# A change to a kernel

A Trainium2 kernel in raw Bass. Each change is traced through the code before it is run; then its result is given, and at the end why.

## The inputs

From the reference program:

~~~python
kernel_name = 'mk_adaln_ffn_d2_seqx_r8_a4c9dd'
~~~

The reference program's inputs, by name, type and shape:

~~~text
x: float32 [128, 32, 512]
itok_B_78_3631: int32 [128]
itok_B_3_7: int32 [128]
L0_cond_log_dt: float32 [32]
L0_cond_C: float32 [32, 64, 2]
L0_cond_log_A_real: float32 [32, 64]
L0_cond_A_imag: float32 [32, 64]
L0_cond_D: float32 [32]
L0_ffn_base_w: float32 [512, 512]
L0_ffn_base_b: float32 [512]
L0_ffn_A: float32 [64, 512]
L0_ffn_B: float32 [16, 512, 64]
L0_ffn_router_w: float32 [16, 512]
L1_cond_weight: float32 [8, 512, 512]
L1_ffn_weight: float32 [512, 512]
L1_ffn_bias: float32 [512]
L1_ffn_centroids: float32 [64, 512]
L1_ffn_assignments: int32 [512]
~~~

## The kernel

This version passes the check below. Parts that the changes do not touch are left out, as marked.

~~~python
import math
from contextlib import ExitStack
import concourse.bass as bass
from concourse import mybir
P = 128
B, H, L = 128, 32, 512
LB = L // P
NM = 64
E, R = 16, 64
NP = E * R // P
AR = R + E
IDS = 8
C = 64
GH = 4
NG = H // GH
# ... lines 16 to 23 stand in the diff
SCALING = 0.5
# ... lines 25 to 31 stand in the diff
F32R = mybir.dt.float32r
I32 = mybir.dt.int32
U32 = mybir.dt.uint32
ALU = mybir.AluOpType
ACT = mybir.ActivationFunctionType
AX = mybir.AxisListType.X
def build(nc, x, lengths, adapter_ids, log_dt, ssm_c, log_a_real, a_imag, ssm_d, base_w, base_b,
          lora_a, lora_b, router_w, cond_w, ffn_w, ffn_bias, centroids, assignments, out):
    ctx = ExitStack()
    def sem(name):
        return ctx.enter_context(nc.semaphore(name))
    def alloc(stack, name, shape, dt=F32):
        return stack.enter_context(nc.sbuf_tensor(name, shape, dt))
    k_dram = nc.dram_tensor("k_rev", (2, H, KPITCH), F32, kind="Internal").ap()
    x1_dram = nc.dram_tensor("x1_sorted", (B * H, L), F32, kind="Internal").ap()
    with ctx:
        ident = alloc(ctx, "ident", [P, P])
        tile_id = alloc(ctx, "tile_adapter", [1, NTD], I32)
        tile_src = alloc(ctx, "tile_of_part", [1, NTD], I32)
        sort_row = alloc(ctx, "sorted_row", [P, H], U32)
        sort_now = alloc(ctx, "sorted_row_of_group", [P, GH], U32)
# ... lines 53 to 61 stand in the diff
        xg = [alloc(l0, f"x_group_{n}", [P, GH, L]) for n in range(2)]
        arw = [alloc(l0, f"a_router_{n}", [P, LB, AR], F32R) for n in ("hi", "lo")]
        sk = [alloc(l0, f"hankel_{n}", [P, 2, L], F32R) for n in range(GH)]
# ... lines 65 to 94 left out
        def carve(cols, parts=P):
# ... lines 96 to 139 left out
        count = carve(IDS)
# ... lines 141 to 155 left out
        row_f = carve(NTD)
        row_pad = carve(NTD)
        l0.close()
# ... lines 159 to 193 stand in the diff
        def bank(name):
            return ctx.enter_context(nc.psum_tensor(name, [P, 512], F32))
        acc = [bank(f"acc{i}") for i in range(GH)]
        wb = [bank(f"work{i}") for i in range(2)]
        bb = [bank(f"bcast{i}") for i in range(2)]
# ... lines 199 to 205 left out
        s_cst = sem("pool_constants_ready")
# ... lines 207 to 210 left out
        s_dn = sem("dve_layer1_chain")
# ... lines 212 to 218 left out
        t_rdy = sem("slot_tables_ready")
# ... lines 220 to 233 left out
        s_whi = sem("weights_hi")
        s_wlo = sem("weights_lo")
# ... lines 236 to 258 left out
        a_done = sem("head_accumulated")
        xb_rdy = sem("x_plus_bias")
        x1_rdy = sem("x1_ready")
# ... lines 262 to 267 stand in the diff
        m_hi = sem("merged_hi")
        m_lo = sem("merged_lo")
        ct_mm = sem("merged_cT_in_psum")
        ct_ev = sem("merged_cT_evacuated")
        mc_ps = sem("merged_c_in_psum")
        mc_hi = sem("merged_c_hi")
# ... lines 274 to 285 stand in the diff
        cnt_ps = sem("hit_counts_in_psum")
        cs_rdy = sem("cluster_sel_ready")
        rs_ps = sem("row_sel_in_psum")
        s_rl = [sem(f"rows_loaded_{n}") for n in range(RB)]
        xe_ps = sem("x1T_in_psum")
        xe_hi = sem("x1T_hi")
        xe_lo = sem("x1T_lo")
# ... lines 293 to 299 left out
        def weight_out(k, part):
            if k < NP:
                return bw[part][:, k, :]
            if k < NP + LB:
                return w0[part][:, k - NP, :]
            if k < NWT:
# ... lines 306 to 312 stand in the diff
        class Chain:
            def __init__(self, eng, s, base=0):
                self.eng, self.s, self.base, self.n = eng, s, base, 0
                self.others = {}
            def after(self, ins, other=None):
                if other is not None:
                    self.others[other.name] = self.others.get(other.name, 0) + 1
                    ins.then_inc(other, 1)
                    self.eng.wait_ge(other, self.others[other.name])
                    return
                self.n += 1
                ins.then_inc(self.s, 1)
                self.eng.wait_ge(self.s, self.base + self.n)
# ... lines 326 to 333 left out
        def _(sp):
# ... lines 335 to 346 left out
            sp.dma_start(w_id[:, :, :], base_w.rearrange("(a p) l -> p a l", p=P)).then_inc(s_w0l, 16)
# ... lines 348 to 351 left out
            sp.wait_ge(s_cst, 1)
            sp.dma_start(d_add[FA - 1:FA, :], ssm_d.rearrange("(a h) -> a h", a=1)).then_inc(s_db, 16)
            sp.dma_start(b0_bc[:, :], bass.AP(base_b.tensor, 0, [[0, P], [1, L]])).then_inc(s_db, 16)
            for i in range(GH):
                load_x(sp, 1, i, 1)
            cw = cond_w.rearrange("e (a p) k -> e p a k", p=P)
            sp.wait_ge(s_rev, 4)
            sp.dma_start(w_id[:, :, :], ffn_w.rearrange("(a p) o -> p a o", p=P)).then_inc(s_fwl, 16)
            sp.dma_start(cent_raw, centroids).then_inc(s_fwl, 16)
            sp.wait_ge(s_klo, 1)
            for n in range(2):
                dst = bass.AP(k_dram.tensor, n * H * KPITCH, [[FB, FA], [KPITCH, H], [1, FB]])
                sp.dma_start(dst, k_split[n].bitcast(F32)).then_inc(s_kst, 16)
                dst0 = bass.AP(k_dram.tensor, n * H * KPITCH + L, [[KPITCH, H], [1, P]])
                sp.dma_start(dst0, k_zero).then_inc(s_kst, 16)
            sp.wait_ge(s_kst, 64)
# ... lines 368 to 374 stand in the diff
                    load_hankel(sp, g, i)
            with sp.Fori(0, (NG - 2) // XB) as t:
                for n in range(XB):
                    g = XB * t + n
                    hankels(g + 1)
                    sp.wait_ge(sn_rdy, g + 1)
# ... lines 381 to 418 stand in the diff
        def _(pool):
            g = nc.gpsimd
            pool.sem_inc(o_rdy, RB)
# ... lines 422 to 425 left out
            chain.after(g.affine_select(out=low, in_=low, compare_op=ALU.is_ge, fill=0.0, base=-1, pattern=[[-1, B]],
                            channel_multiplier=1), s_sort)
            chain.after(g.memset(one_s, 1.0), s_sort)
            chain.after(g.memset(tri8, 1.0))
            chain.after(g.affine_select(out=tri8, in_=tri8, compare_op=ALU.is_ge, fill=0.0, base=-1,
                            pattern=[[1, IDS], [-1, IDS]], channel_multiplier=0), s_sort)
            chain.after(g.memset(ident[:, :], 0.0))
            chain.after(g.affine_select(out=ident[:, :], in_=ident[:, :], compare_op=ALU.not_equal, fill=1.0, base=0,
                            pattern=[[-1, P]], channel_multiplier=1), s_id)
# ... lines 435 to 437 left out
            chain.after(g.affine_select(out=quad, in_=quad, compare_op=ALU.is_equal, fill=0.0, base=0,
                            pattern=[[1, TB], [-1, TB], [0, H]], channel_multiplier=0), s_sort)
# ... lines 440 to 444 left out
            chain.after(g.memset(phase_off[0:NM, :], 0.25), s_cst)
            chain.after(g.memset(phase_off[NM:P, :], 0.0), s_cst)
            chain.after(g.iota(bval, [[-1, FB]], base=FB - 1, channel_multiplier=0, **imprecise), s_cst)
# ... lines 448 to 456 stand in the diff
                g.tensor_copy(w_rev[:, a, :].rearrange("p (k q) -> p k q", q=P),
                              w_id[:, a, :].rearrange("p (k q) -> p k q", q=P)[:, :, ::-1]).then_inc(s_rev, 1)
# ... lines 459 to 464 left out
            for part in range(2):
                chain.after(g.affine_select(out=sv, in_=sv, compare_op=ALU.not_equal, fill=1.0, base=-E * part,
                                            pattern=[[-2, NP], [-1, 2], [0, R]], channel_multiplier=1))
            chain.after(g.tensor_copy(sel[:, :, :], sel32), s_cst)
            def y_low(h, i):
                pool.wait_ge(y_hi, h + 1)
                g.tensor_tensor(yT[1][:, :, i, :], y32[i % 2][:, :, :], yT[0][:, :, i, :].bitcast(F32),
                                ALU.subtract).then_inc(y_lo, 1)
            def x_bias(h, n, i):
                pool.wait_ge(u_ps, h + 1)
                g.tensor_tensor(xg[n][:, i, :], xg[n][:, i, :], b0_bc[:, :], ALU.add).then_inc(xb_rdy, 1)
# ... lines 476 to 496 left out
            def group(gr, n, stores):
# ... lines 498 to 505 left out
                for i in range(1, GH):
# ... lines 507 to 509 left out
                    if i == 1 and not first:
                        pool.wait_ge(x1_st[(n - 1) % XB], 16 * GH * stores)
# ... lines 512 to 518 left out
            with pool.Fori(0, (NG - 2) // XB) as t:
                for n in range(XB):
                    group(XB * t + n + 1, (n + 1) % XB, t + 1)
# ... lines 522 to 529 stand in the diff
                if not (isinstance(stores, int) and stores == 0):
                    pool.wait_ge(s_out[n], 16 * stores)
                g.tensor_copy(row_now[n][:, :], slot_row[:, bass.ds(t, 1)]).then_inc(row_rdy, 1)
            def finish(t, n, loads):
                pool.wait_ge(ft_sel, t + 1)
                pool.wait_ge(s_rl[n], 16 * loads)
                pool.wait_ge(row_rdy, t + 1)
                g.tensor_tensor(outt[n], dsel[n][:, :], rows[n], ALU.add).then_inc(o_rdy, 1)
# ... lines 538 to 553 left out
        def _(act):
# ... lines 555 to 572 left out
            for k in range(NWT):
                act.wait_ge(s_wps, k + 1)
                cols = LB * AR if k == NWT - 1 else L
# ... lines 576 to 587 stand in the diff
                    act.wait_ge(y_ps, h - 1)
                a.activation(uT[i % 2][0][:, :, :], wb[0][:, :], ACT.Copy).then_inc(u_hi, 1)
            def y_high(h, i, first=False):
# ... lines 591 to 593 left out
                a.activation(yT[0][:, :, i, :], y32[i % 2][:, :, :], ACT.Copy).then_inc(y_hi, 1)
            def ar_evac(gr):
                act.wait_ge(ar_ps, gr + 1)
                a.activation(lgT[:, :], wb[0][R:AR, :], ACT.Copy).then_inc(ar_ev, 1)
                a.activation(res[0:R, :], wb[0][0:R, :], ACT.Copy).then_inc(ar_ev, 1)
            def g_high(gr, j):
# ... lines 600 to 602 left out
                a.activation(gT[j % 2][0][:, :], g32[j % 2][:, :], ACT.Copy).then_inc(g_hi, 1)
# ... lines 604 to 611 left out
            def group(gr, last):
                nxt = GH * gr + GH
# ... lines 614 to 620 left out
                a.activation(cTs[:, :], bb[1][0:2 * E, :], ACT.Copy).then_inc(ct_sb, 1)
                g_high(gr, 0)
                g_high(gr, 1)
                for i in range(1, GH):
                    if not last:
                        y_high(nxt + i, i)
# ... lines 627 to 686 stand in the diff
            for t in range(NT // RB * RB + 1, NT):
                x_high(t, t % 2, xe_ps, xe_hi)
        @block.vector
        def _(dve):
# ... lines 691 to 696 stand in the diff
            chain = Chain(dve, s_dve)
            dve.wait_ge(s_ids, 32)
# ... lines 699 to 835 left out
            def weight_low(k, cols):
                dve.wait_ge(s_whi, k + 1)
                v.tensor_tensor(weight_out(k, 1), weight_in_psum(k, cols), weight_out(k, 0).bitcast(F32),
                                ALU.subtract).then_inc(s_wlo, 1)
# ... lines 840 to 866 left out
            def routing(gr):
# ... lines 868 to 899 left out
                v.tensor_tensor(cst[:, :, E:2 * E], rcomb[:, :, :], cst[:, :, 0:E], ALU.subtract).then_inc(c_rdy, 1)
                assert ch.n == ROUTE, ch.n
            u_low(0, 0)
            for i in range(GH):
                if i + 1 < GH:
# ... lines 905 to 915 stand in the diff
                if not last:
                    u_low(nxt, 0)
# ... lines 918 to 921 left out
                for i in range(1, GH):
                    if not last:
                        y_mask(nxt + i, i)
# ... lines 925 to 936 stand in the diff
                    v.tensor_tensor(xg[n][:, i, :], acc[i][:, :], xg[n][:, i, :], ALU.add).then_inc(x1_rdy, 1)
            group(0, 0, False)
            with dve.Fori(0, (NG - 2) // XB) as t:
# ... lines 940 to 978 stand in the diff
                elif part == 1:
                    dve.wait_ge(dt_exp, st + 1)
                    ch.after(v.reduce_sum(dsum[:, :], dexp[:, :, :], AX))
                    ch.after(v.scalar_tensor_tensor(dthr[:, :], dsum[:, :], 0.01, slot_off[:, bass.ds(TD * st, TD)],
                                                    ALU.mult, ALU.add))
                elif part == 2:
                    ch.after(v.tensor_tensor(hits[:, :, :], dexp[:, :, :], per_tile(dthr[:, :]), ALU.is_gt))
# ... lines 986 to 1018 stand in the diff
                v.tensor_tensor(dense[n % 2][:, :], acc[n][:, :], b1_bc[:, :], ALU.add).then_inc(ft_ev, 1)
                dve.wait_ge(ft_ev, t + RB + 1)
# ... lines 1021 to 1028 stand in the diff
            for t in range(NT // RB * RB, NT):
                if t + 1 < NT:
                    x_low(t + 1, (t + 1) % 2, xe_hi, xe_lo)
                select(t, t % RB)
        @block.tensor
        def _(pe):
            mm = nc.tensor.matmul
            pe.wait_ge(s_sort, 3)
            pe.wait_ge(t_mat, 1)
            mm(wb[0][:, 0:IDS], one_s, oh8, start=True, stop=True).then_inc(t_cnt, 1)
# ... lines 1039 to 1123 left out
            def gates(gr, j):
                if j >= 2:
                    pe.wait_ge(g_mul, NP * gr + j - 1)
                mm(bb[j % 2][:, :], sel[:, j, :], cTs[:, :], start=True, stop=True).then_inc(bc_ps, 1)
            def experts(gr, j):
                pe.wait_ge(g_lo, NP * gr + j + 1)
                for i in range(GH):
# ... lines 1131 to 1133 left out
                    if j == NP - 1:
                        last.then_inc(a_done, 1)
                if j < NP - 1:
                    last.then_inc(d_done, 1)
            pe.wait_ge(t_rdy, 5)
            u_transpose(0, 0, 0, 1)
            for i in range(GH):
# ... lines 1141 to 1145 left out
                    pe.wait_ge(y_ms, i)
                y_conv(i, i, 1)
                weight(NWT + i)
# ... lines 1149 to 1155 stand in the diff
                base(gr, 1)
                if not last:
                    u_transpose(nxt, 0, n2, loads)
# ... lines 1159 to 1170 left out
                for i in range(1, GH):
                    if not last:
                        pe.wait_ge(y_ms, nxt + i)
# ... lines 1174 to 1184 left out
            group(0, 0, False, 1)
            with pe.Fori(0, (NG - 2) // XB) as t:
# ... lines 1187 to 1260 stand in the diff
                steps = [(a, b, k) for a, b in ((0, 0), (0, 1), (1, 0)) for k in range(LB)]
                for s in steps:
                    a, b, k = s
                    m = mm(acc[n][:, :], xts[n % 2][a][:, k, :],
# ... lines 1265 to 1273 stand in the diff
                dense_tile(t, t % RB, t // RB + 1)
_INS = ["x", "itok_B_78_3631", "itok_B_3_7", "L0_cond_log_dt", "L0_cond_C", "L0_cond_log_A_real", "L0_cond_A_imag",
        "L0_cond_D", "L0_ffn_base_w", "L0_ffn_base_b", "L0_ffn_A", "L0_ffn_B", "L0_ffn_router_w",
# ... lines 1277 to 1296 left out
~~~

## The check

Each version is built for the chip and then run in the instruction-level simulator with its race detector on. The run must end, and the outputs must be finite and agree with the reference within bounds. A version can fail by a data race, a semaphore race, a deadlock, NaN or inf, wrong values, a read of memory that it has not written, or a refusal by the build. The simulator fills memory that was never written with NaN and refuses most reads of bytes that still belong to an earlier tile. The race detector takes semaphore waits and drains, with what follows from them, as order. Queue order serves between TensorE's matmuls and transposes, except in the row-tile case below; on another engine it does not order a compute instruction's write after an earlier compute instruction's read, whatever the distance. It also counts as data races, when nothing orders them, two engines on one PSUM bank and 32-partition quadrant, reads included; two matmuls from different row tiles of one tiling mode into one bank and quadrant; and two Pool instructions in which different Q7 cores both read or both write the same 16 partitions, the cores being counted from each operand's start partition. A wait on an engine's compute instruction covers its earlier compute instructions. Most reads of SBUF or PSUM bytes last written under another tensor's name are refused, padding included.

## Change 1, to the kernel above

~~~diff
--- before.py
+++ after.py
@@ -16,8 +16,9 @@
 XB = 3
 TB = 4
 NT = B // TB + IDS - 1
-TD = 4
-NTD = -(-NT // (2 * TD)) * 2 * TD
+TD = 5
+TK = 3
+NTD = TD * IDS
 RB = 4
 FA, FB = 16, 32
 KPITCH = L + P
@@ -25,7 +26,6 @@
 MAGIC = 1.5 * 2.0 ** 23
 TURN = 6.283185
 ROUTE = 24
-NS = NTD // TD
 DOTS = 6
 NWT = LB + 1 + NP
 F32 = mybir.dt.float32
@@ -53,9 +53,7 @@
         slot_off = alloc(ctx, "slot_threshold_added", [P, NTD])
         slot_row = alloc(ctx, "slot_out_row", [P, NTD], U32)
         w_id = alloc(ctx, "cond_w", [P, LB, L])
-        ctb = alloc(ctx, "merged_cT", [P, L])
-        cent_raw = ctb[0:C, :]
-        twin = alloc(ctx, "twin_identity", [P, C])
+        ctb0 = alloc(ctx, "merged_cT_0", [C, L])
         l0 = ExitStack()
         bw = [alloc(l0, f"lora_b_{n}", [P, NP, L], F32R) for n in ("hi", "lo")]
         w0 = [alloc(l0, f"base_w_{n}", [P, LB, L], F32R) for n in ("hi", "lo")]
@@ -159,35 +157,46 @@
         l1 = ExitStack()
         mw = [alloc(l1, f"merged_w_{n}", [P, IDS, LB, L], F32R) for n in ("hi", "lo")]
         mc = alloc(l1, "merged_c", [P, IDS, LB, 2 * C], F32R)
-        l1b = ExitStack()
-        w_sp = [[alloc(l1b, f"cond_w_{m}_{n}", [P, LB, L], F32R) for m in ("hi", "lo")] for n in (1, 0)]
-        w_sp = w_sp[::-1]
-        f_w = [alloc(l1b, f"ffn_wT_{n}", [P, LB, L], F32R) for n in ("hi", "lo")]
-        f_c = alloc(l1b, "centroidsT", [P, LB, 2 * C], F32R)
-        l1b.close()
+        raws = ExitStack()
+        raw_late = alloc(raws, "cond_w_raw_3", [P, LB, L])
+        raw_a = alloc(raws, "cond_w_raw_1", [P, LB, L])
+        alloc(raws, "ffn_w_and_centroids_here", [P, 2 * LB * L + LB * C])
+        raw_b = alloc(raws, "cond_w_raw_2", [P, LB, L])
+        alloc(raws, "two_rows_here", [P, 2 * L])
+        ctb = [ctb0, alloc(raws, "merged_cT_1", [C, L])]
+        cent_raw = ctb[0][:, :]
+        raws.close()
+        raw = [w_id, raw_a, raw_b, raw_late]
+        fold = ExitStack()
+        w_sp = [alloc(fold, f"cond_w_{m}", [P, LB, L], F32R) for m in ("hi", "lo")]
+        f_w = [alloc(fold, f"ffn_wT_{n}", [P, LB, L], F32R) for n in ("hi", "lo")]
+        f_c = alloc(fold, "centroidsT", [P, LB, C])
+        xts = [[alloc(fold, f"x1T_{m}_{n}", [P, LB, P], F32R) for m in ("hi", "lo")] for n in range(2)]
+        rows2 = [alloc(fold, f"dots_rows_{n}", [P, L]) for n in range(2)]
+        dots = alloc(fold, "dots", [P, TD, C])
+        dexp = alloc(fold, "dots_exp", [P, TD, C])
+        hits = alloc(fold, "hits", [P, TD, C])
+        hitmax = alloc(fold, "hit_any_of_step", [P, TD, C])
+        hitany = alloc(fold, "hit_any", [P, C])
+        dmax = alloc(fold, "dots_max", [P, TD])
+        dsum = alloc(fold, "dots_sum", [P, TD])
+        dthr = alloc(fold, "dots_threshold", [P, TD])
+        query = alloc(fold, "query_sel", [P, NTD])
+        fold.close()
         rows = [w_id[:, n, :] for n in range(RB)]
         outt = [alloc(l1, f"out_tile_{n}", [P, L])[:, :] for n in range(RB)]
-        xts = [[alloc(l1, f"x1T_{m}_{n}", [P, LB, P], F32R) for m in ("hi", "lo")] for n in range(2)]
-        dots = alloc(l1, "dots", [P, TD, C])
-        dexp = alloc(l1, "dots_exp", [P, TD, C])
-        hits = alloc(l1, "hits", [P, TD, C])
-        row_now = [alloc(l1, f"out_row_of_tile_{n}", [P, 1], U32) for n in range(RB)]
-        hitmax = alloc(l1, "hit_any_of_step", [P, TD, C])
-        hitany = alloc(l1, "hit_any", [P, C])
-        dmax = alloc(l1, "dots_max", [P, TD])
-        dsum = alloc(l1, "dots_sum", [P, TD])
-        dthr = alloc(l1, "dots_threshold", [P, TD])
-        query = alloc(l1, "query_sel", [P, NTD])
-        csel = alloc(l1, "cluster_sel", [C, P])
+        dense = [alloc(l1, f"dense_{n}", [P, L]) for n in range(2)]
+        dsel = [alloc(l1, f"dense_sel_{n}", [P, L]) for n in range(RB)]
+        rowsel = alloc(l1, "row_sel", [P, L])
+        b1_bc = alloc(l1, "ffn_bias_bc", [P, L])
         onehot = alloc(l1, "assign_onehot", [C, L])
         assign_i = alloc(l1, "assign_i", [C, L], I32)
         assign_f = alloc(l1, "assign_f", [C, L])
+        ones = alloc(l1, "ones", [P, P])
+        csel = alloc(l1, "cluster_sel", [C, P])
         cidx = alloc(l1, "cluster_index", [C, 1])
-        ones = alloc(l1, "ones", [P, P])
-        rowsel = alloc(l1, "row_sel", [P, L])
-        b1_bc = alloc(l1, "ffn_bias_bc", [P, L])
-        dense = [alloc(l1, f"dense_{n}", [P, L]) for n in range(2)]
-        dsel = [alloc(l1, f"dense_sel_{n}", [P, L]) for n in range(RB)]
+        row_now = [alloc(l1, f"out_row_of_tile_{n}", [P, 1], U32) for n in range(RB)]
+        assert (2 * RB + 2 + 2 + 3) * L + 2 * P + 1 + RB <= 4 * LB * L + LB * C
         l1.close()
         k_split = [yT[n][0:FA, :, :, :].rearrange("a k i b -> a (k i b)")[:, 0:H * FB]
                    .rearrange("a (h b) -> a h b", h=H) for n in range(2)]
@@ -262,6 +271,7 @@
         x1_st = [sem(f"x1_stored_{n}") for n in range(XB)]
         s_fwl = sem("ffn_w_loaded")
         s_cwl = sem("cond_w_loaded")
+        s_raw = [sem(f"cond_w_raw_loaded_{n}") for n in range(4)]
         cw_hi = sem("cond_w_hi")
         cw_lo = sem("cond_w_lo")
         m_ps = sem("merged_in_psum")
@@ -274,12 +284,12 @@
         mc_ev = sem("merged_c_ready")
         s_l1l = sem("layer1_rows_loaded")
         s_l1c = sem("layer1_consts")
-        s_rd = [sem(f"dots_rows_loaded_{n}") for n in range(RB)]
+        s_rd = [sem(f"dots_rows_loaded_{n}") for n in range(2)]
         xd_ps = sem("dots_x1T_in_psum")
         xd_hi = sem("dots_x1T_hi")
         xd_lo = sem("dots_x1T_lo")
         dm_ps = sem("dots_in_psum")
-        dt_half = sem("dots_half_copied")
+        dt_half = sem("dots_halves_copied")
         dt_ev = sem("dots_evacuated")
         dt_sh = sem("dots_shifted_ready")
         dt_exp = sem("dots_exp_ready")
@@ -306,7 +316,7 @@
                 return arw[part][:, :, :]
             if k < NWT + LB:
                 return f_w[part][:, k - NWT, :]
-            return f_c[:, :, C * part:C * part + C]
+            return f_c[:, :, :]
         def weight_in_psum(k, cols):
             src = acc[k % GH][:, 0:cols]
             return src.rearrange("p (k c) -> p k c", k=LB) if k in (NWT - 1, NWT + LB) else src
@@ -368,7 +378,8 @@
             for i in range(GH):
                 load_hankel(sp, 0, i)
             sp.wait_ge(s_wps, NWT + LB)
-            sp.dma_start(w_id[:, :, :], cw[0, :, :, :]).then_inc(s_cwl, 16)
+            for e in range(3):
+                sp.dma_start(raw[e][:, :, :], cw[e, :, :, :]).then_inc(s_raw[e], 16)
             def hankels(g):
                 for i in range(GH):
                     sp.wait_ge(y_ps, GH * g + i - GH + 1)
@@ -381,38 +392,54 @@
                     for i in range(GH):
                         load_x(sp, (n + 2) % XB, i, g + 2)
             hankels(NG - 1)
-            with sp.Fori(1, IDS) as e:
-                sp.wait_ge(cw_lo, LB * e)
-                sp.dma_start(w_id[:, :, :], cw[bass.ds(e, 1), :, :, :].rearrange("e p a k -> p (e a) k")
-                             ).then_inc(s_cwl, 16)
-            sp.wait_ge(cw_lo, LB * IDS)
+            sp.wait_ge(x1_st[XB - 1], 16 * GH * len(range(XB - 1, NG, XB)))
+            sp.wait_ge(a_done, GH * NG)
+            sp.dma_start(raw[3][:, :, :], cw[3, :, :, :]).then_inc(s_raw[3], 16)
+            for e in range(4, IDS):
+                sp.wait_ge(ct_mm, e - 3)
+                sp.dma_start(raw[e % 4][:, :, :], cw[e, :, :, :]).then_inc(s_raw[e % 4], 16)
+            sp.wait_ge(ct_mm, 5)
+            sp.dma_start(w_id[:, :, :], cw[0, :, :, :]).then_inc(s_cwl, 16)
             for n in range(XB):
                 sp.wait_ge(x1_st[n], 16 * GH * len(range(n, NG, XB)))
             sp.wait_ge(t_rdy, 5)
+            sp.wait_ge(mc_ps, IDS)
             x1_tiles = x1_dram.rearrange("(t p) l -> t p l", p=P)
-            def load_rows(t, n, s):
+            def load_rows(t, dst, s):
                 src = sp.value_load(tile_src[0:1, bass.ds(t, 1)], min_val=0, max_val=B // TB - 1)
-                sp.dma_start(rows[n], x1_tiles[bass.ds(src, 1), :, :].rearrange("t p l -> (t p) l")
-                             ).then_inc(s[n], 16)
+                sp.dma_start(dst, x1_tiles[bass.ds(src, 1), :, :].rearrange("t p l -> (t p) l")
+                             ).then_inc(s, 16)
+            def dots_rows(t, n):
+                sp.wait_ge(xd_ps, t - 1)
+                load_rows(t, rows2[n][:, :], s_rd[n])
+            def fold_step(e, n, tiles=TD):
+                for w in range(2, 2 + tiles):
+                    dots_rows(TD * e + w, (n + w) % 2)
+            for t in range(2):
+                load_rows(t, rows2[t][:, :], s_rd[t])
+            sp.wait_ge(cw_lo, LB)
+            sp.dma_start(w_id[:, :, :], cw[1, :, :, :]).then_inc(s_cwl, 16)
+            fold_step(0, 0)
+            with sp.Fori(0, IDS // 2 - 1) as t:
+                for n in range(2):
+                    sp.wait_ge(cw_lo, LB * (2 * t + n + 2))
+                    sp.dma_start(w_id[:, :, :], cw[bass.ds(2 * t + n + 2, 1), :, :, :]
+                                 .rearrange("e p a k -> p (e a) k")).then_inc(s_cwl, 16)
+                    fold_step(2 * t + n + 1, 1 - n)
+            sp.wait_ge(cw_lo, LB * IDS)
             for n in range(RB):
-                load_rows(n, n, s_rd)
-            sp.wait_ge(mc_ps, IDS)
+                load_rows(n, rows[n], s_rl[n])
+            fold_step(IDS - 1, 1, TD - 2)
+            sp.wait_ge(m_ps, LB * IDS)
             sp.dma_start(b1_bc[:, :], bass.AP(ffn_bias.tensor, 0, [[0, P], [1, L]])).then_inc(s_l1l, 16)
             sp.dma_start(assign_i[:, :], bass.AP(assignments.tensor, 0, [[0, C], [1, L]])).then_inc(s_l1l, 16)
-            with sp.Fori(1, NTD // RB) as c:
-                for n in range(RB):
-                    sp.wait_ge(xd_ps, RB * c + n - RB + 1)
-                    load_rows(RB * c + n, n, s_rd)
-            sp.wait_ge(xd_ps, NTD)
-            for n in range(RB):
-                load_rows(n, n, s_rl)
             with sp.Fori(1, NT // RB) as c:
                 for n in range(RB):
                     sp.wait_ge(o_rdy, RB * c + n + 1)
-                    load_rows(RB * c + n, n, s_rl)
+                    load_rows(RB * c + n, rows[n], s_rl[n])
             for t in range(NT // RB * RB, NT):
                 sp.wait_ge(o_rdy, t + 1)
-                load_rows(t, t % RB, s_rl)
+                load_rows(t, rows[t % RB], s_rl[t % RB])
             for n in range(RB):
                 sp.wait_ge(s_out[n], 16 * len(range(n, NT, RB)))
         @block.gpsimd
@@ -448,9 +475,6 @@
             chain.after(g.iota(aval, [[-1, FA]], base=FA - 1, channel_multiplier=0, **imprecise), s_cst)
             chain.after(g.iota(pos, [[P, LB]], base=P - 1, channel_multiplier=-1, **imprecise), s_cst)
             chain.after(g.memset(k_zero, 0.0))
-            chain.after(g.tensor_copy(twin[:, :], ident[:, 0:C]))
-            chain.after(g.affine_select(out=twin[:, :], in_=twin[:, :], compare_op=ALU.not_equal, fill=1.0, base=-C,
-                                        pattern=[[-1, C]], channel_multiplier=1), s_cst)
             chain.after(g.iota(iota_e[:, :], [[-1, E]], base=E, channel_multiplier=0, **imprecise), s_cst)
             pool.wait_ge(s_w0l, 16)
             for a in range(4):
@@ -522,8 +546,9 @@
             group(NG - 1, (NG - 1) % XB, (NG - 2) // XB + 1)
             scatter(NG - 1, (NG - 1) % XB, True)
             pool.wait_ge(mc_ps, IDS)
+            g.memset(hitmax[:, :, :], 0.0).then_inc(s_l1c, 1)
+            pool.wait_ge(m_ps, LB * IDS)
             g.memset(ones[:, :], 1.0).then_inc(s_l1c, 1)
-            g.memset(hitmax[:, :, :], 0.0).then_inc(s_l1c, 1)
             g.iota(cidx[:, :], [[0, 1]], base=0, channel_multiplier=1, **imprecise).then_inc(s_l1c, 1)
             out_rows = out.rearrange("b h l -> (b h) l")
             def next_row(t, n, stores):
@@ -576,12 +601,10 @@
                 a.activation(weight_out(k, 0), weight_in_psum(k, cols), ACT.Copy).then_inc(s_whi, 1)
             def layer1_weight_high(k):
                 act.wait_ge(s_wps, NWT + k + 1)
+                if k == 0:
+                    act.wait_ge(s_cst, 7)
                 a.activation(weight_out(NWT + k, 0), weight_in_psum(NWT + k, L if k < LB else LB * C), ACT.Copy
                              ).then_inc(s_whi, 1)
-            def split_high(e, o, n):
-                if o == 0:
-                    act.wait_ge(s_cwl, 16 * e + 16)
-                a.activation(w_sp[n][0][:, o, :], w_id[:, o, :], ACT.Copy).then_inc(cw_hi, 1)
             def u_high(h, i, first=False):
                 act.wait_ge(u_ps, h + 1)
                 if not (first and i < 2):
@@ -627,60 +650,66 @@
                         if i + 1 < GH:
                             u_high(nxt + i + 1, i + 1)
                     g_high(gr, i + 1)
-                    if last:
-                        split_high(0, i - 1, 0)
                 for j in range(GH + 1, NP):
                     g_high(gr, j)
-                    if last and j == GH + 1:
-                        split_high(0, LB - 1, 0)
                 if not last:
                     ar_evac(gr + 1)
             with act.Fori(0, NG - 1) as gr:
                 group(gr, False)
             group(NG - 1, True)
-            act.wait_ge(x1_st[XB - 1], 16 * GH * len(range(XB - 1, NG, XB)))
+            def centroids_pair(j):
+                for n in range(2):
+                    act.wait_ge(ct_mm, 2 * j + n + 1)
+                    a.activation(ctb[n][:, :], wb[n][0:C, :], ACT.Copy).then_inc(ct_ev, 1)
+                for n in range(2):
+                    act.wait_ge(mc_ps, 2 * j + n + 1)
+                    a.activation(mc[:, bass.ds(2 * j + n, 1), :, 0:C].rearrange("p e k c -> p (e k) c"),
+                                 bb[n][:, 0:LB * C].rearrange("p (k c) -> p k c", k=LB), ACT.Copy).then_inc(mc_hi, 1)
+            act.sem_inc(ct_ev, 2)
+            for n in range(XB):
+                if n == XB - 1:
+                    act.wait_ge(x1_st[n], 16 * GH * len(range(n, NG, XB)))
             act.wait_ge(a_done, GH * NG)
-            def merged(e, n, last):
-                if not last:
-                    if not isinstance(e, int):
-                        act.wait_ge(mc_ps, e)
-                    for o in range(LB):
-                        split_high(e + 1, o, 1 - n)
-                act.wait_ge(ct_mm, e + 1)
-                a.activation(ctb[:, :], wb[0][:, :], ACT.Copy).then_inc(ct_ev, 1)
-                for k in range(LB):
-                    act.wait_ge(m_ps, LB * e + k + 1)
-                    a.activation(mw[0][:, bass.ds(e, 1), k, :].rearrange("p e f -> p (e f)"), acc[k][:, :],
-                                 ACT.Copy).then_inc(m_hi, 1)
-                act.wait_ge(mc_ps, e + 1)
-                a.activation(mc[:, bass.ds(e, 1), :, 0:C].rearrange("p e k c -> p (e k) c"),
-                             wb[1][:, 0:LB * C].rearrange("p (k c) -> p k c", k=LB), ACT.Copy).then_inc(mc_hi, 1)
-            merged(0, 0, False)
+            with act.Fori(0, IDS // 2) as j:
+                centroids_pair(j)
             for n in range(XB - 1):
                 act.wait_ge(x1_st[n], 16 * GH * len(range(n, NG, XB)))
-            with act.Fori(0, IDS // 2 - 1) as t:
-                for n in range(2):
-                    merged(2 * t + n + 1, 1 - n, False)
-            merged(IDS - 1, 1, True)
+            def split_high(e, k):
+                if k == 0:
+                    act.wait_ge(s_cwl, 16 * e + 16)
+                if isinstance(e, int) and e == 0:
+                    act.wait_ge(ct_mm, IDS)
+                else:
+                    act.wait_ge(m_ps, LB * e + k - 3)
+                a.activation(w_sp[0][:, :, P * k:P * k + P], w_id[:, :, P * k:P * k + P], ACT.Copy).then_inc(cw_hi, 1)
             def x_high(t, n, ps, hi):
                 act.wait_ge(ps, t + 1)
                 a.activation(xts[n][0][:, :, :], wb[n][:, :], ACT.Copy).then_inc(hi, 1)
             def dots_exp(st):
                 act.wait_ge(dt_sh, st + 1)
                 a.activation(dexp[:, :, :], dots[:, :, :], ACT.Exp, scale=10.0).then_inc(dt_exp, 1)
-            for t in range(TD + 1):
-                x_high(t, t % 2, xd_ps, xd_hi)
-            with act.Fori(1, NS - 1) as st:
-                for w in range(TD):
-                    x_high(TD * st + w + 1, (w + 1) % 2, xd_ps, xd_hi)
-                    if w == 0:
-                        dots_exp(st - 1)
-            for w in range(TD - 1):
-                x_high(TD * (NS - 1) + w + 1, (w + 1) % 2, xd_ps, xd_hi)
-                if w == 0:
-                    dots_exp(NS - 2)
-            dots_exp(NS - 1)
+            def fold_step(e, n, first, last):
+                for k in range(LB):
+                    x_high(TD * e + k + 1, (n + k + 1) % 2, xd_ps, xd_hi)
+                    if k == 0 and not first:
+                        dots_exp(e - 1)
+                    act.wait_ge(m_ps, LB * e + k + 1)
+                    a.activation(mw[0][:, bass.ds(e, 1), k, :].rearrange("p e f -> p (e f)"), acc[k][:, :],
+                                 ACT.Copy).then_inc(m_hi, 1)
+                    if not last:
+                        split_high(e + 1, k)
+                if not last:
+                    x_high(TD * e + TD, (n + 1) % 2, xd_ps, xd_hi)
+            for k in range(LB):
+                split_high(0, k)
+            x_high(0, 0, xd_ps, xd_hi)
+            fold_step(0, 0, True, False)
+            with act.Fori(0, IDS // 2 - 1) as t:
+                for n in range(2):
+                    fold_step(2 * t + n + 1, 1 - n, False, False)
+            fold_step(IDS - 1, 1, False, True)
             x_high(0, 0, xe_ps, xe_hi)
+            dots_exp(IDS - 1)
             with act.Fori(0, NT // RB) as c:
                 for n in range(RB):
                     x_high(RB * c + n + 1, (n + 1) % 2, xe_ps, xe_hi)
@@ -691,6 +720,7 @@
             v = nc.vector
             dve.sem_inc(x1_rdy, GH)
             dve.sem_inc(dt_ev, 2)
+            dve.sem_inc(mc_ev, 2)
             dve.sem_inc(xd_lo, 2)
             dve.sem_inc(xe_lo, 2)
             dve.sem_inc(ft_ev, RB)
@@ -905,11 +935,6 @@
                     u_low(i + 1, i + 1)
                 y_mask(i, i, True)
                 weight_low(NWT + i, L)
-            weight_low(NWT + LB, LB * C)
-            def split_low(e, o, n):
-                dve.wait_ge(cw_hi, LB * e + o + 1)
-                v.tensor_tensor(w_sp[n][1][:, o, :], w_id[:, o, :], w_sp[n][0][:, o, :].bitcast(F32),
-                                ALU.subtract).then_inc(cw_lo, 1)
             def group(gr, n, last):
                 nxt = GH * gr + GH
                 routing(gr)
@@ -925,12 +950,8 @@
                         if i + 1 < GH:
                             u_low(nxt + i + 1, i + 1)
                     gated(gr, i + 1)
-                    if last:
-                        split_low(0, i - 1, 0)
                 for j in range(GH + 1, NP):
                     gated(gr, j)
-                    if last and j == GH + 1:
-                        split_low(0, LB - 1, 0)
                 for i in range(GH):
                     dve.wait_ge(a_done, GH * gr + i + 1)
                     dve.wait_ge(xb_rdy, GH * gr + i + 1)
@@ -940,39 +961,36 @@
                 for n in range(XB):
                     group(XB * t + n + 1, (n + 1) % XB, False)
             group(NG - 1, (NG - 1) % XB, True)
-            def merged(e, n, last):
-                if not last:
-                    for o in range(LB):
-                        split_low(e + 1, o, 1 - n)
-                for k in range(LB):
-                    dve.wait_ge(m_hi, LB * e + k + 1)
-                    v.tensor_tensor(mw[1][:, bass.ds(e, 1), k, :].rearrange("p e f -> p (e f)"), acc[k][:, :],
-                                    mw[0][:, bass.ds(e, 1), k, :].rearrange("p e f -> p (e f)").bitcast(F32),
-                                    ALU.subtract).then_inc(m_lo, 1)
-                dve.wait_ge(mc_hi, e + 1)
-                both = mc[:, bass.ds(e, 1), :, :].rearrange("p e k c -> p (e k) c")
-                v.tensor_tensor(both[:, :, C:2 * C], wb[1][:, 0:LB * C].rearrange("p (k c) -> p k c", k=LB),
-                                both[:, :, 0:C].bitcast(F32), ALU.subtract).then_inc(mc_ev, 1)
-            merged(0, 0, False)
-            with dve.Fori(0, IDS // 2 - 1) as t:
+            with dve.Fori(0, IDS // 2) as j:
                 for n in range(2):
-                    merged(2 * t + n + 1, 1 - n, False)
-            merged(IDS - 1, 1, True)
+                    dve.wait_ge(mc_hi, 2 * j + n + 1)
+                    both = mc[:, bass.ds(2 * j + n, 1), :, :].rearrange("p e k c -> p (e k) c")
+                    v.tensor_tensor(both[:, :, C:2 * C], bb[n][:, 0:LB * C].rearrange("p (k c) -> p k c", k=LB),
+                                    both[:, :, 0:C].bitcast(F32), ALU.subtract).then_inc(mc_ev, 1)
+            def split_low(e, k):
+                dve.wait_ge(cw_hi, LB * e + k + 1)
+                cols = slice(P * k, P * k + P)
+                v.tensor_tensor(w_sp[1][:, :, cols], w_id[:, :, cols], w_sp[0][:, :, cols].bitcast(F32),
+                                ALU.subtract).then_inc(cw_lo, 1)
             def x_low(t, n, hi, lo):
                 dve.wait_ge(hi, t + 1)
                 v.tensor_tensor(xts[n][1][:, :, :], wb[n][:, :].rearrange("p (k b) -> p k b", k=LB),
                                 xts[n][0][:, :, :].bitcast(F32), ALU.subtract).then_inc(lo, 1)
             def per_tile(t):
                 return t.rearrange("p (t o) -> p t o", o=1).broadcast_to([P, TD, C])
-            def dots_part(st, b, part):
+            def dots_part(st, part):
                 ch = Chain(dve, s_dn, DOTS * st + (0, 1, 3, 5)[part])
                 if part == 0:
                     dve.wait_ge(dm_ps, TD * st + TD)
-                    halves = acc[b][:, :].rearrange("p (t m c) -> p t m c", t=TD, m=2)
-                    v.tensor_copy(dots[:, :, :], halves[:, :, 1, :]).then_inc(dt_half, 1)
-                    dve.wait_ge(dt_half, st + 1)
-                    v.tensor_tensor(dots[:, :, :], dots[:, :, :], halves[:, :, 0, :], ALU.add).then_inc(dt_ev, 1)
-                    dve.wait_ge(dt_ev, st + 3)
+                    halves = [(slice(0, TK), bb[0][:, 0:2 * C * TK].rearrange("p (t m c) -> p t m c", t=TK, m=2)),
+                              (slice(TK, TD), bb[1][:, 0:2 * C * (TD - TK)]
+                               .rearrange("p (t m c) -> p t m c", t=TD - TK, m=2))]
+                    for ts_, h in halves:
+                        v.tensor_copy(dots[:, ts_, :], h[:, :, 1, :]).then_inc(dt_half, 1)
+                    dve.wait_ge(dt_half, 2 * st + 2)
+                    for ts_, h in halves:
+                        v.tensor_tensor(dots[:, ts_, :], dots[:, ts_, :], h[:, :, 0, :], ALU.add).then_inc(dt_ev, 1)
+                    dve.wait_ge(dt_ev, 2 * st + 4)
                     ch.after(v.reduce_max(dmax[:, :], dots[:, :, :], AX))
                     v.tensor_tensor(dots[:, :, :], dots[:, :, :], per_tile(dmax[:, :]), ALU.subtract
                                     ).then_inc(dt_sh, 1)
@@ -986,33 +1004,48 @@
                     ch.after(v.reduce_max(query[:, bass.ds(TD * st, TD)], hits[:, :, :], AX))
                 else:
                     ch.after(v.tensor_tensor(hitmax[:, :, :], hitmax[:, :, :], hits[:, :, :], ALU.max))
-            for t in range(TD + 1):
-                x_low(t, t % 2, xd_hi, xd_lo)
+            def fold_step(e, n, first, last):
+                for k in range(LB):
+                    x_low(TD * e + k + 1, (n + k + 1) % 2, xd_hi, xd_lo)
+                    if not first:
+                        dots_part(e - 1, k)
+                    dve.wait_ge(m_hi, LB * e + k + 1)
+                    v.tensor_tensor(mw[1][:, bass.ds(e, 1), k, :].rearrange("p e f -> p (e f)"), acc[k][:, :],
+                                    mw[0][:, bass.ds(e, 1), k, :].rearrange("p e f -> p (e f)").bitcast(F32),
+                                    ALU.subtract).then_inc(m_lo, 1)
+                    if not last:
+                        split_low(e + 1, k)
+                if not last:
+                    x_low(TD * e + TD, (n + 1) % 2, xd_hi, xd_lo)
+            for k in range(LB):
+                split_low(0, k)
+                if k == 0:
+                    x_low(0, 0, xd_hi, xd_lo)
+            dve.wait_ge(s_l1c, 1)
+            dve.wait_ge(t_rdy, 5)
+            fold_step(0, 0, True, False)
+            with dve.Fori(0, IDS // 2 - 1) as t:
+                for n in range(2):
+                    fold_step(2 * t + n + 1, 1 - n, False, False)
+            fold_step(IDS - 1, 1, False, True)
+            x_low(0, 0, xe_hi, xe_lo)
+            for part in range(3):
+                dots_part(IDS - 1, part)
+                if part == 0:
+                    x_low(1, 1, xe_hi, xe_lo)
+            dots_part(IDS - 1, 3)
+            ch = Chain(dve, s_dn, DOTS * IDS)
+            ch.after(v.reduce_max(hitany[:, :], hitmax[:, :, :].rearrange("p t c -> p c t"), AX))
+            x_low(2, 0, xe_hi, xe_lo)
+            dve.wait_ge(s_l1l, 32)
             dve.wait_ge(s_l1c, 3)
-            dve.wait_ge(t_rdy, 5)
-            dots_part(0, 0, 0)
-            def dots_step(st, b, last):
-                for w in range(TD):
-                    if not (last and w == TD - 1):
-                        x_low(TD * st + w + 1, (w + 1) % 2, xd_hi, xd_lo)
-                    if w < TD - 1:
-                        dots_part(st - 1, 1 - b, w + 1)
-                dots_part(st, b, 0)
-            with dve.Fori(0, NS // 2 - 1) as c:
-                for b in range(2):
-                    dots_step(2 * c + b + 1, 1 - b, False)
-            dots_step(NS - 1, 1, True)
-            for part in range(1, 4):
-                dots_part(NS - 1, 1, part)
-            dve.wait_ge(s_l1l, 32)
-            ch = Chain(dve, s_dn, DOTS * NS)
-            ch.after(v.reduce_max(hitany[:, :], hitmax[:, :, :].rearrange("p t c -> p c t"), AX))
             ch.after(v.tensor_copy(assign_f[:, :], assign_i[:, :]))
             v.tensor_scalar(onehot[:, :], assign_f[:, :], cidx[:, 0:1], None, ALU.is_equal).then_inc(cs_rdy, 1)
             dve.wait_ge(cnt_ps, 1)
-            v.tensor_scalar(csel[:, :], acc[1][0:C, 0:P], 0.5, None, ALU.is_gt).then_inc(cs_rdy, 1)
+            v.tensor_scalar(csel[:, :], bb[0][0:C, 0:P], 0.5, None, ALU.is_gt).then_inc(cs_rdy, 1)
+            x_low(3, 1, xe_hi, xe_lo)
             dve.wait_ge(rs_ps, 1)
-            v.tensor_copy(rowsel[:, :], acc[1][:, :]).then_inc(cs_rdy, 1)
+            v.tensor_copy(rowsel[:, :], bb[1][:, :]).then_inc(cs_rdy, 1)
             dve.wait_ge(cs_rdy, 3)
             def select(t, n):
                 dve.wait_ge(ft_ps, t + 1)
@@ -1021,8 +1054,10 @@
                 dve.wait_ge(o_rdy, t + 1)
                 v.scalar_tensor_tensor(dsel[n][:, :], dense[n % 2][:, :], query[:, bass.ds(t, 1)],
                                        rowsel[:, :], ALU.mult, ALU.mult).then_inc(ft_sel, 1)
-            x_low(0, 0, xe_hi, xe_lo)
-            with dve.Fori(0, NT // RB) as c:
+            x_low(RB, 0, xe_hi, xe_lo)
+            for t in range(RB):
+                select(t, t)
+            with dve.Fori(1, NT // RB) as c:
                 for n in range(RB):
                     x_low(RB * c + n + 1, (n + 1) % 2, xe_hi, xe_lo)
                     select(RB * c + n, n)
@@ -1149,7 +1184,8 @@
             weight(NWT + LB)
             pe.wait_ge(u_lo, GH)
             ar_project(0)
-            pe.wait_ge(s_wlo, NWT + LB + 1)
+            pe.wait_ge(s_wlo, NWT + LB)
+            pe.wait_ge(s_whi, NWT + LB + 1)
             def group(gr, n, last, loads):
                 nxt, n2 = GH * gr + GH, (n + 1) % XB
                 base(gr, 0, with_logits=True)
@@ -1187,74 +1223,75 @@
                 for n in range(XB):
                     group(XB * t + n + 1, (n + 1) % XB, False, t + 1 + (n + 2) // XB)
             group(NG - 1, (NG - 1) % XB, True, 0)
-            def merge(e, n):
-                pe.wait_ge(cw_lo, LB * e + LB)
-                first = isinstance(e, int) and e == 0
-                for b in range(2):
+            def centroids_pair(j2, u):
+                e = 4 * j2 + 2 * u
+                for n in range(2):
+                    pe.wait_ge(s_raw[2 * u + n], 16 * j2 + 16)
+                    pe.wait_ge(ct_ev, e + n + 1)
                     for o in range(LB):
-                        last = mm(wb[0][:, :], f_c[:, o, :], w_sp[n][b][:, o, :], start=(b == o == 0),
-                                  stop=(b == 1 and o == LB - 1))
-                last.then_inc(ct_mm, 1)
+                        last = mm(wb[n][0:C, :], f_c[:, o, :], raw[2 * u + n][:, o, :], start=(o == 0),
+                                  stop=(o == LB - 1))
+                    last.then_inc(ct_mm, 1)
+                for n in range(2):
+                    pe.wait_ge(ct_ev, e + n + 3)
+                    pe.wait_ge(mc_ev, e + n + 1)
+                    for k in range(LB):
+                        last = mm(bb[n][:, C * k:C * k + C], ctb[n][:, P * k:P * k + P], ident[0:C, 0:C],
+                                  start=True, stop=True)
+                    last.then_inc(mc_ps, 1)
+            with pe.Fori(0, IDS // 4) as j2:
+                for u in range(2):
+                    centroids_pair(j2, u)
+            def transpose_rows(src, bank):
+                for k in range(LB):
+                    last = nc.tensor.transpose(wb[bank][:, P * k:P * k + P], src[:, P * k:P * k + P], ident[:, :])
+                return last
+            def fold_step(e, n, last, tiles2):
                 steps = [(a, b, o) for a, b in ((0, 0), (0, 1), (1, 0)) for o in range(LB)]
-                for k in range(LB):
-                    if first:
-                        pe.wait_ge(x1_rdy, GH * NG + k + 1)
-                    else:
-                        pe.wait_ge(m_lo, LB * e + k - 3)
-                    for s in steps:
-                        a, b, o = s
-                        last = mm(acc[k][:, :], w_sp[n][a][:, o, P * k:P * k + P], f_w[b][:, o, :],
-                                  start=s == steps[0], stop=s == steps[-1])
-                    last.then_inc(m_ps, 1)
-                pe.wait_ge(ct_ev, e + 1)
-                if not first:
-                    pe.wait_ge(mc_ev, e)
-                for k in range(LB):
-                    last = mm(wb[1][:, C * k:C * k + C], ctb[:, P * k:P * k + P], twin[:, :], start=True, stop=True)
-                last.then_inc(mc_ps, 1)
-            merge(0, 0)
-            with pe.Fori(0, IDS // 2 - 1) as t:
-                for n in range(2):
-                    merge(2 * t + n + 1, 1 - n)
-            merge(IDS - 1, 1)
-            def transpose_rows(n, bank, s, count):
-                pe.wait_ge(s[n], 16 * count)
-                for k in range(LB):
-                    last = nc.tensor.transpose(wb[bank][:, P * k:P * k + P], rows[n][:, P * k:P * k + P], ident[:, :])
-                return last
-            def dots_step(c, last):
-                for w in range(2 * TD):
-                    t, nxt, b = 2 * TD * c + w, w + 1, w // TD
-                    if not (last and nxt == 2 * TD):
+                for w in range(TD):
+                    t = TD * e + w
+                    if not (last and w == TD - 1):
+                        turn = TD * n + w + 1
                         pe.wait_ge(xd_lo, t + 2)
-                        transpose_rows(nxt % RB, nxt % 2, s_rd, (2 * TD // RB) * c + nxt // RB + 1).then_inc(xd_ps, 1)
+                        pe.wait_ge(s_rd[turn % 2], 16 * (tiles2 + turn // 2 + 1))
+                        transpose_rows(rows2[turn % 2], turn % 2).then_inc(xd_ps, 1)
+                    if w < LB:
+                        pe.wait_ge(cw_lo, LB * e + w + 1)
+                        if isinstance(e, int) and e == 0:
+                            pe.wait_ge(x1_rdy, GH * NG + w + 1)
+                        else:
+                            pe.wait_ge(m_lo, LB * e + w - 3)
+                        for s in steps:
+                            a, b, o = s
+                            m = mm(acc[w][:, :], w_sp[a][:, o, P * w:P * w + P], f_w[b][:, o, :],
+                                   start=s == steps[0], stop=s == steps[-1])
+                        m.then_inc(m_ps, 1)
                     pe.wait_ge(xd_lo, t + 3)
-                    if w % TD == 0:
-                        pe.wait_ge(dt_ev, 2 * c + b + 1)
-                    e = pe.value_load(tile_id[0:1, bass.ds(t, 1)], min_val=0, max_val=IDS - 1)
-                    at = 2 * C * (w % TD)
+                    if w == 0:
+                        pe.wait_ge(dt_ev, 2 * e + 2)
+                    ad = pe.value_load(tile_id[0:1, bass.ds(t, 1)], min_val=0, max_val=IDS - 1)
+                    bank, at = (bb[0], 2 * C * w) if w < TK else (bb[1], 2 * C * (w - TK))
                     for a in range(2):
                         cols = 2 * C if a == 0 else C
                         for k in range(LB):
-                            m = mm(acc[b][:, at:at + cols], xts[w % 2][a][:, k, :],
-                                   mc[:, bass.ds(e, 1), k, 0:cols].rearrange("p e f -> p (e f)"),
+                            m = mm(bank[:, at:at + cols], xts[(TD * n + w) % 2][a][:, k, :],
+                                   mc[:, bass.ds(ad, 1), k, 0:cols].rearrange("p e f -> p (e f)"),
                                    start=(a == k == 0), stop=(a == 1 and k == LB - 1))
                     m.then_inc(dm_ps, 1)
-            transpose_rows(0, 0, s_rd, 1).then_inc(xd_ps, 1)
-            pe.wait_ge(mc_ev, IDS)
-            with pe.Fori(0, NS // 2 - 1) as c:
-                dots_step(c, False)
-            dots_step(NS // 2 - 1, True)
-            pe.wait_ge(s_dn, DOTS * NS + 1)
-            mm(acc[1][0:C, 0:P], hitany[:, :], ones[:, :], start=True, stop=True).then_inc(cnt_ps, 1)
-            pe.wait_ge(cs_rdy, 2)
-            mm(acc[1][:, :], csel[:, :], onehot[:, :], start=True, stop=True).then_inc(rs_ps, 1)
-            pe.wait_ge(cs_rdy, 3)
+            pe.wait_ge(mc_ev, IDS + 2)
+            pe.wait_ge(s_rd[0], 16)
+            transpose_rows(rows2[0], 0).then_inc(xd_ps, 1)
+            fold_step(0, 0, False, 0)
+            with pe.Fori(0, IDS // 2 - 1) as t:
+                fold_step(2 * t + 1, 1, False, TD * t)
+                fold_step(2 * t + 2, 0, False, TD * t + TD)
+            fold_step(IDS - 1, 1, True, TD * (IDS // 2 - 1))
             def dense_tile(t, n, loads):
                 if not (isinstance(t, int) and t + 1 == NT):
                     nxt = n + 1
                     pe.wait_ge(xe_lo, t + 2)
-                    transpose_rows(nxt % RB, nxt % 2, s_rl, loads + nxt // RB).then_inc(xe_ps, 1)
+                    pe.wait_ge(s_rl[nxt % RB], 16 * (loads + nxt // RB))
+                    transpose_rows(rows[nxt % RB], nxt % 2).then_inc(xe_ps, 1)
                 pe.wait_ge(xe_lo, t + 3)
                 pe.wait_ge(ft_ev, t + 1)
                 e = pe.value_load(tile_id[0:1, bass.ds(t, 1)], min_val=0, max_val=IDS - 1)
@@ -1265,9 +1302,20 @@
                            mw[b][:, bass.ds(e, 1), k, :].rearrange("p e f -> p (e f)"),
                            start=s == steps[0], stop=s == steps[-1])
                 m.then_inc(ft_ps, 1)
+            pe.wait_ge(xd_lo, NTD + 2)
+            pe.wait_ge(s_rl[0], 16)
+            transpose_rows(rows[0], 0).then_inc(xe_ps, 1)
             pe.wait_ge(m_lo, LB * IDS)
-            transpose_rows(0, 0, s_rl, 1).then_inc(xe_ps, 1)
-            with pe.Fori(0, NT // RB) as c:
+            dense_tile(0, 0, 1)
+            dense_tile(1, 1, 1)
+            pe.wait_ge(s_dn, DOTS * IDS + 1)
+            pe.wait_ge(s_l1c, 3)
+            mm(bb[0][0:C, 0:P], hitany[:, :], ones[:, :], start=True, stop=True).then_inc(cnt_ps, 1)
+            dense_tile(2, 2, 1)
+            pe.wait_ge(cs_rdy, 2)
+            mm(bb[1][:, :], csel[:, :], onehot[:, :], start=True, stop=True).then_inc(rs_ps, 1)
+            dense_tile(3, 3, 1)
+            with pe.Fori(1, NT // RB) as c:
                 for n in range(RB):
                     dense_tile(RB * c + n, n, c + 1)
             for t in range(NT // RB * RB, NT):
~~~

### Trace

1. Hunks in order.
- Constants: TD=5, TK=3, NTD=40 (40 before too); NS goes.
- Allocation: `ctb0` replaces `ctb`, `twin` goes; `raws` and `fold` are two overlays after `mc`, and the tail of `l1` is a third over them. `f_c` becomes one fp32 copy.
- New semaphores `s_raw[4]`; `s_rd` shrinks to 2.
- SP: raw loads, rows in `rows2`, cond_w reloads, then `rows` in `w_id`.
- Pool: twin removed, `hitmax` memset first, `ones`/`cidx` after `m_ps` 32.
- ACT: `s_cst` 7 wait, `centroids_pair`, `split_high` by column block, `fold_step`.
- DVE: the same steps, dots from bb[0] and bb[1], tail with `x_low(RB, ...)` ahead of `select(0..3)`.
- PE: `centroids_pair`, `fold_step`, four peeled `dense_tile` calls, `cnt_ps` and `rs_ps` in between.

2. Space. Persistent bytes: ident 512, tile_id 160, tile_src 160, sort_row 128, sort_now 32 padded, slot_off 160, slot_row 160, w_id 8192, ctb0 2048: 11552. mw takes 131072 and mc 16384, to 159008. Fold: w_sp 16384, f_w 16384, f_c 1024, xts 8192, rows2 4096, four dots buffers 5120, hitany 256, three smalls 96, query 160: 51712. The end is 210720, under about 208 KiB. Raws end at 205088+2048=207136. It fits.

3. Overlays. raw_late lies on w_sp hi, raw_a on w_sp lo, the placeholder on f_w and f_c, raw_b on xts, ctb_1 on dots and part of dexp. The l1 tail needs 7941 words of 8448 and ends inside f_w. Could w_sp be written while raws are read? `act.wait_ge(ct_mm, IDS)` precedes split_high(0), and all raw reads are behind ct_mm 8. Tail writers: `ones`, b1_bc and assign_i follow m_ps 32; dense and dsel follow ft_ps. How raw_a and f_w lie against the rest of l0 depends on lines 65 to 155, left out.

4. Counts on `s_cst`. Printed increments without the twin: phase_off twice, bval, aval, pos, iota_e, sel copy, making 7. `act.wait_ge(s_cst, 7)` is reachable. Waits in left-out lines cannot be judged.

5. Operands. `f_c` and `raw` are both fp32, as are `ctb` and `ident`, so no matmul mixes fp32 with float32r. The f_c bank is only copied by ACT; PE now waits `s_whi` NWT+LB+1 and `s_wlo` NWT+LB, both reached.

6. centroids_pair. First trip, e=0: ct_ev 1 and 2 are met by `act.sem_inc(ct_ev, 2)`; mc_ev 1 and 2 by DVE's initial 2; the ctb reads wait ct_ev 3 and 4. At e=2 bb[0] waits mc_ev 3, which is DVE's first subtract. At e=6 the waits are ct_ev 9, 10 and mc_ev 7, 8. ctb[0] is rewritten by ACT after ct_mm 3, queued on PE behind the ctb reads of pair 0; PE matmuls complete in program order. raw[e%4] reloads wait ct_mm e-3, and w_id for cw[0] waits ct_mm 5. All close.

7. fold_step rows. Tile t goes to rows2[t%2]; SP waits xd_ps t-1, the transpose of tile t-2. PE's count for tile 5e+w+1: e=0 w=0 gives turn 1, 16; e=3 (n=1, tiles2=5) w=0 gives turn 6, 16*(5+3+1)=144, tile 16, its ninth load on buffer 0; e=7 w=3 gives turn 9, 16*(15+4+1)=320, tile 39. Right.

8. fold_step weights. split_high(e+1,k) waits m_ps 4e+k+1, the merge that last read those columns. SP reloads w_id at cw_lo 4, 8, ... 28, then 32 before `rows`. Can SP's cw_lo wait starve rows? Before tiles 7 to 11 it needs cw_lo 8, which needs only tiles up to 4; tiles to 6 are loaded. No.

9. Dots. bb of step e waits dt_ev 2e+2: initial 2 plus two per step. DVE's part 0 of e-1 comes after x_low(5e+1), whose transpose PE issued earlier in that turn. The chain counts per step are 1, 2, 2, 1, adding up to DOTS=6. Widths are 384 and 256 columns, inside one bank each. Closed.

10. Tail, by hand. PE: transpose xe tile 0 (xe_ps 1); dense_tile(0) transposes tile 1 and computes; dense_tile(1) transposes tile 2; s_dn 49, then cnt_ps; dense_tile(2) transposes tile 3 (xe_ps 4); cs_rdy 2, then rs_ps; dense_tile(3) has nxt=4 and waits `pe.wait_ge(s_rl[nxt % RB], 16 * (loads + nxt // RB))` = s_rl[0] at 32. The ft_ev waits are 1 to 4, met by the initial RB.

11. Does DVE keep up? It runs x_low(0), part 0 of step 7, x_low(1), parts 1 to 3, hitany, x_low(2), csel, x_low(3), rowsel. Each x_low here has its transpose behind met waits, and ACT runs x_high(0), dots_exp(7), x_high(1) and so on. Next comes `x_low(RB, 0, xe_hi, xe_lo)`, tile 4, which waits xe_hi 5. Only x_high(4) gives that, and it waits xe_ps 5, which is the transpose in dense_tile(3).

12. Can row tile 4 be loaded by then? Its slot is rows[0], still in use for tile 0. SP runs `sp.wait_ge(o_rdy, RB * c + n + 1)` with c=1, n=0: o_rdy 5. Pool starts it at 4 with `pool.sem_inc(o_rdy, RB)`; the fifth is `finish(0)`, which waits `ft_sel` 1. ft_sel is incremented in `select`, and select(0) stands after x_low(4) on DVE. VectorE is a strict FIFO, so it cannot run ahead.

13. The cycle: DVE x_low(4) → ACT x_high(4) → PE transpose 4 → SP load of tile 4 → Pool finish(0) → DVE select(0), behind x_low(4). Does an early completion of dense_tile(0) open it? It gives ft_ps only, and select(0) is not reached. The removed form placed select(0) after x_low(1), and x_low(4) just before select(3), when finish(0) could already run. Prefetching four tiles ahead exceeds the four row slots.

14. Weighing. The cycle holds on every schedule. A suspicion left open is a possible overlap of early raw_a or f_w writes with left-out l0 tensors, and no printed line shows a fault there. The forecast is that the run stops at the start of the dense phase, with DVE on xe_hi 5, ACT on xe_ps 5, PE on s_rl[0] 32, SP on o_rdy 5 and Pool on ft_sel 1.

Verdict before the run: it deadlocks (chance of passing: 3 in 100).

### Result

The version deadlocked.

~~~text
DeadlockException: Deadlock detected!
simulate(): machine quiescent with 16 timeline(s) still parked — deadlock:
  Core 0: PE waits for SP, SP waits for PL, PL waits for DVE, DVE waits for ACT, ACT waits for PE.
  The program has branches, so an instruction said to be still to come may never run.
  Core 0: PE is stuck at I-6923 (Matmult, kernel.py:1247): rows_loaded_0 (Sem211) is 16 and must be >= 32. SP I-808 (DMACopy, kernel.py:410) would add 16, but comes 5 instructions after I-7554, where SP is stuck; 1 more instruction would add to it.
  Core 0: SP is stuck at I-7554 (FusedRegOps, just before kernel.py:409): out_tile_ready (Sem221) is 4 and must be >= 5. PL I-1335 (TensorTensor
~~~

## Trying a fix

Step 13 names this cycle. The message's PE wait is `s_rl[0]`, `rows_loaded_0` at 16 of 32; SP's is `o_rdy`, `out_tile_ready` at 4 of 5; the text is cut inside SP's line. `x_low(RB, ...)` must follow `select(0, 0)`; its former place before `select(3, 3)` does.

~~~diff
--- before.py
+++ after.py
@@ -1055,6 +1055,7 @@
                 v.scalar_tensor_tensor(dsel[n][:, :], dense[n % 2][:, :], query[:, bass.ds(t, 1)],
                                        rowsel[:, :], ALU.mult, ALU.mult).then_inc(ft_sel, 1)
-            x_low(RB, 0, xe_hi, xe_lo)
             for t in range(RB):
+                if t == RB - 1:
+                    x_low(RB, 0, xe_hi, xe_lo)
                 select(t, t)
             with dve.Fori(1, NT // RB) as c:
~~~

`select(0, 0)` now raises `ft_sel` before `x_low(RB, ...)`, so `finish(0)` brings `o_rdy` to 5, SP loads tile 4 and PE's wait for 32 is met. `select(1)` and `select(2)` need only tiles 1 and 2, whose matmuls precede the transpose of tile 4. No count or space changes. The steady dense loop keeps its order. The remaining risk is a race or a stale read in the dense phase that the deadlock hid; none shows in the printed lines. Chance of passing: 88 in 100.

The patched version passed the check.

The run confirms that the cycle is gone and that the dense phase after it passes the check; the patched version was not run on a chip. The patch cures the fault by putting the call back in its old order, ahead of `select(3, 3)`. It gives up only the hoist of tile 4's low part ahead of the first three selects. By the printed waits the call could also stand directly after `select(0, 0)`; that order was not run.

## Why change 1 failed

The Trainium skill's PSUM page states that VectorE queues are strict FIFO, so a blocked `x_low` holds back every later `select`. Before the change, the loop ran `x_low` only one tile ahead of `select`. The first reuse of a row slot therefore came after the select that lets Pool free it. A chip would hang too (not run).

The trace in hindsight. The forecast of a deadlock was right, and steps 11 to 13 decided it.

These numbers hold when recounted: the space end 210720, the raws end 207136, the tail's 7941 words, the `s_rd` counts 144 and 320, and `s_dn` 49.

Steps 3 and 4 left open the overlap with left-out `l0` tensors and the left-out `s_cst` waits. The patched version keeps both the layouts and the counts and passes the check, which settles those doubts for the check only.

To carry over. When a prefetch is hoisted, compare its distance with the number of buffer slots: an instruction that waits for a slot to be refilled must not stand, on one in-order engine, ahead of the instruction on whose increment the freeing of that slot depends.
